# A change to a kernel

A Trainium2 kernel in raw Bass. Each change is traced through the code before it is run; then its result is given, and at the end why.

## The inputs

From the reference program:

~~~python
kernel_name = 'mk_flamingo_gated_d1_seqx_r4_7b8cae'
~~~

The reference program's inputs, by name, type and shape:

~~~text
x: float32 [4, 512, 512]
ctx_1024: float32 [4, 512, 256]
g_xattn: float32 [1]
g_ffn: float32 [1]
L0_xattn_Wq: float32 [128, 256]
L0_xattn_bq: float32 [128]
L0_xattn_Wk: float32 [128, 256]
L0_xattn_bk: float32 [128]
L0_ffn_weight: float32 [512, 512]
L0_ffn_gamma: float32 [512]
L0_ffn_beta: float32 [512]
L0_ffn_ln_weight: float32 [512]
L0_ffn_ln_bias: float32 [512]
~~~

## The kernel

This version passes the check below. Parts that the changes do not touch are left out, as marked.

~~~python
import concourse.bass as bass
from concourse import mybir
from contextlib import ExitStack
def flamingo_block_kernel(nc, x, x_t, ctx_t, g_xattn, g_ffn, wq_t, bq, wk_t, bk,
                          weight_t, gamma, beta, ln_weight, ln_bias_t, out):
    f32 = mybir.dt.float32
    f32r = mybir.dt.float32r
    ALU = mybir.AluOpType
    ACT = mybir.ActivationFunctionType
    AX = mybir.AxisListType
    P = 128
    B, L, N = x.shape
    C = ctx_t.shape[1]
    D = wq_t.shape[1]
    T = L // P
    KN = N // P
    KC = C // P
    EPS = 1e-5
    WARM = 7
    HALF = T // 2
    es = ExitStack()
    with es:
        def sb(name, shape, dt=f32):
            return es.enter_context(nc.sbuf_tensor(name, shape, dt))
        def pb(name, shape):
            return es.enter_context(nc.psum_tensor(name, shape, f32))
        def sem(name):
            return es.enter_context(nc.semaphore(name))
# ... lines 29 to 38 left out
        gain = sb("gain", [P, N])
# ... lines 40 to 47 left out
        w_max = sb("w_max", [P, 1])
        w_scale = sb("w_scale", [P, 1])
        ident = sb("ident", [P, P])
# ... lines 51 to 53 left out
        ctx_hi = sb("ctx_hi", [P, B - 1, KC, L], f32r)
        ctx_lo = sb("ctx_lo", [P, B - 1, KC, L], f32r)
        x_sb = sb("x_sb", [P, T, N])
        xt_raw = sb("xt_raw", [P, T, KN, P])
        xt_hi = sb("xt_hi", [P, T, KN, P], f32r)
        xt_lo = sb("xt_lo", [P, T, KN, P], f32r)
        q_hi = sb("q_hi", [P, L], f32r)
        q_lo = sb("q_lo", [P, L], f32r)
        q_hi_later = sb("q_hi_later", [P, B, L], f32r)
        q_lo_later = sb("q_lo_later", [P, B, L], f32r)
        k_hi = sb("k_hi", [P, B, L], f32r)
        k_lo = sb("k_lo", [P, B, L], f32r)
        neg_max = sb("neg_max", [P, T])
        row_sum = sb("row_sum", [P, T])
        row_inv = sb("row_inv", [P, T])
        prob = sb("prob", [P, T, L])
# ... lines 70 to 89 left out
        ps_score = [pb(f"ps_score{i}", [P, L]) for i in range(2)]
        ps_turn = [pb(f"ps_turn{i}", [P, L]) for i in range(2)]
        ps_y = [pb(f"ps_y{i}", [P, L]) for i in range(2)]
        ps_ffn = [pb(f"ps_ffn{i}", [P, N]) for i in range(2)]
# ... lines 94 to 103 left out
        xt_in = [sem(f"xt_in{t}") for t in range(T)]
        out_stored = [sem(f"out_stored{t}") for t in range(T)]
        ident_done = sem("ident_done")
        tanh_done = sem("tanh_done")
        sign_done = sem("sign_done")
        wmax_done = sem("wmax_done")
        scale_done = sem("scale_done")
        half_done = sem("half_done")
        lnb_done = sem("lnb_done")
        gain_done = sem("gain_done")
        shift_done = sem("shift_done")
        w_hi_done = sem("w_hi_done")
        w_lo_done = sem("w_lo_done")
        ctx_hi_done = [sem(f"ctx_hi_done{b}") for b in range(1, B)]
        ctx_lo_done = sem("ctx_lo_done")
        proj_ready = sem("proj_ready")
        proj_hi = sem("proj_hi")
        proj_lo = sem("proj_lo")
        q_moved = sem("q_moved")
        score_ready = sem("score_ready")
        pt_ready = sem("pt_ready")
        pt_hi_done = sem("pt_hi_done")
        pt_lo_done = sem("pt_lo_done")
        zt_ready = sem("zt_ready")
        zt_hi_done = sem("zt_hi_done")
# ... lines 129 to 131 left out
        ffn_evac = sem("ffn_evac")
# ... lines 133 to 143 left out
        later_zeroed = sem("later_zeroed")
# ... lines 145 to 149 left out
        rstd2_done = sem("rstd2_done")
# ... lines 151 to 158 left out
        prob_first = (ps_score[0], ps_score[1], ps_ffn[0], ps_y[1])
        prob_later = (ps_score[0], ps_score[1], ps_y[0], ps_y[1])
        proj_bank = (ps_ffn, ps_y, ps_ffn, ps_turn)
        halves = (slice(0, N // 2), slice(N // 2, N))
        half_bank = (ps_ffn[T % 2], ps_score[0])
        def is_first(b):
            return isinstance(b, int) and b == 0
        def prob_bank(b, t):
            return (prob_first if is_first(b) else prob_later)[t]
        def score_bank(b, t):
            return score_first[t] if is_first(b) else ps_score[t % 2]
        @block.sync
        def _(sp):
            def load_ctx(b):
                for k in range(KC):
                    sp.dma_start(ctx_sb[:, b, k, :], ctx_t[b, k * P:(k + 1) * P, :]).then_inc(ctx_in[b][k], 16)
            def load_xt(b, t):
                sp.dma_start(xt_raw[:, t, :, :], x_t[b, t, :, :, :]).then_inc(xt_in[t], 16)
            def load_x(b, t):
                sp.dma_start(x_sb[:, t, :], x[b, t * P:(t + 1) * P, :]).then_inc(x_in[t], 16)
            def store(b, t):
                sp.wait_ge(out_done, T * b + t + 1)
                sp.dma_start(out[b, t * P:(t + 1) * P, :], x1[:, t, :]).then_inc(out_stored[t], 16)
            for t in range(T):
                sp.sem_inc(out_stored[t], 16)
            sp.dma_start(wq_sb[:, :, :], wq_t.rearrange("(k p) d -> p k d", p=P)).then_inc(wq_in, 16)
            load_ctx(0)
            sp.dma_start(wk_sb[:, :, :], wk_t.rearrange("(k p) d -> p k d", p=P)).then_inc(wk_in, 16)
            load_ctx(1)
            for t in range(T):
# ... lines 189 to 193 left out
            for k in range(KN):
                sp.dma_start(w_raw[:, k, :], weight_t[k * P:(k + 1) * P, :]).then_inc(w_in[k], 16)
            for row, dst in ((ln_weight, ln_w), (gamma, gain), (beta, shift)):
                sp.dma_start(dst[:, :], row.rearrange("(a n) -> a n", a=1).broadcast_to([P, N]))\
                  .then_inc(rows_in, 16)
            def load_next(b, t):
                sp.wait_ge(x1_done, T * b + t + 1)
                load_x(b + 1, t)
                sp.wait_ge(xt_lo_done, T * b + t + 1)
                load_xt(b + 1, t)
            load_next(0, 0)
            sp.wait_ge(ffn_evac, 1)
            for to, frm in ((slice(0, P // 2), slice(P // 2, P)), (slice(P // 2, P), slice(0, P // 2))):
                sp.dma_start(h_swap[to, :], shift_h[frm, :]).then_inc(swap_in, 16)
            for t in range(1, T):
                load_next(0, t)
            store(0, 0)
            with sp.Fori(1, B - 1) as b:
                store(b - 1, 1)
                load_next(b, 0)
                store(b - 1, 2)
                load_next(b, 1)
                store(b - 1, T - 1)
                for t in range(2, T):
# ... lines 218 to 223 left out
            t = T - 1
            sp.wait_ge(last_out_done, 1)
            sp.dma_start(out[B - 1, (t - 1) * P:t * P, :], x1[:, t - 1, :]).then_inc(out_stored[t - 1], 16)
            for h, cols in enumerate(halves):
                sp.wait_ge(last_out_done, 2 + h)
                sp.dma_start(out[B - 1, t * P:(t + 1) * P, cols], x1[:, t, cols]).then_inc(last_stored, 16)
            sp.wait_ge(last_stored, 32)
            for t in range(T):
                sp.wait_ge(out_stored[t], 16 * (B + 1 if t < T - 1 else B))
        @block.tensor
        def _(pe):
            def project(b, j):
                if proj_bank[b] is ps_turn:
                    pe.wait_ge(exp_done, T)
                bank = proj_bank[b][j]
                if b == 0 or (b, j) == (1, 0):
                    for k in range(KC):
                        if j == 0:
                            pe.wait_ge(ctx_in[b][k], 16)
                        mm = pe.matmul(bank[:, :], (wq_sb, wk_sb)[j][:, k, :], ctx_sb[:, b, k, :],
                                       start=(k == 0), stop=(k == KC - 1))
                    mm.then_inc(proj_ready, 1)
                    return
                w_hi, w_lo = ((wq_hi, wq_lo), (wk_hi, wk_lo))[j]
                i = b - 1
                pe.wait_ge(w_lo_done, 2)
                pe.wait_ge(ctx_hi_done[i], 1)
                for n, (lhs, rhs) in enumerate(((w_hi, ctx_hi), (w_lo, ctx_hi), (w_hi, ctx_lo))):
                    if n == 2:
                        pe.wait_ge(ctx_lo_done, i + 1)
                    for k in range(KC):
                        mm = pe.matmul(bank[:, :], lhs[:, k, :], rhs[:, i, k, :],
                                       start=(n == 0 and k == 0), stop=(n == 2 and k == KC - 1))
                mm.then_inc(proj_ready, 1)
            def scores(b, t):
                if is_first(b):
                    if t == 0:
                        pe.wait_ge(proj_lo, 2)
                elif t == 0:
                    pe.wait_ge(q_moved, 2 * b)
                elif t >= 2:
                    pe.wait_ge(exp_done, T * b + t - 1)
                for i, (lhs, rhs) in enumerate(((q_hi, k_hi), (q_hi, k_lo), (q_lo, k_hi))):
                    mm = pe.matmul(score_bank(b, t)[:, :], lhs[:, t * P:(t + 1) * P], rhs[:, b, :],
                                   start=(i == 0), stop=(i == 2))
                mm.then_inc(score_ready, 1)
            def turn(bank, src, ready):
                for k in range(KN):
                    mm = pe.transpose(bank[:, k * P:(k + 1) * P], src[:, k * P:(k + 1) * P], ident[:, :])
                mm.then_inc(ready, 1)
            def turn_prob(b, t):
                pe.wait_ge(prob_done, T * b + t + 1)
                if is_first(b):
                    if t >= 2:
                        pe.wait_ge(proj_lo, (5, 4)[t - 2])
                elif t < 2:
                    pe.wait_ge(exp_done, T * b + t + 3)
                else:
                    pe.wait_ge(x1_done, T * (b - 1) + t + 1)
                turn(prob_bank(b, t), prob[:, t, :], pt_ready)
            def turn_ffn(b, t):
                pe.wait_ge(zw_done, T * b + t + 1)
                turn(ps_turn[t % 2], zw[:, t, :], zt_ready)
            def attend(b, t):
                if t == 0:
                    pe.wait_ge(pt_hi_done, T * (b + 1))
                    if not is_first(b):
                        pe.wait_ge(pt_lo_done, T * b + 3)
                pe.wait_ge(xt_hi_done, T * b + t + 1)
                if t >= 2:
                    pe.wait_ge(x1_done, T * b + t - 1)
                for i, (lhs, rhs) in enumerate(((xt_hi, pt_hi), (xt_lo, pt_hi), (xt_hi, pt_lo))):
                    if i == 1:
                        pe.wait_ge(xt_lo_done, T * b + t + 1)
                    if t == 0 and i == 2:
                        pe.wait_ge(pt_lo_done, T * (b + 1))
                    for k in range(KN):
                        mm = pe.matmul(ps_y[t % 2][:, :], lhs[:, t, k, :], rhs[:, k, :],
                                       start=(k == 0 and i == 0), stop=(k == KN - 1 and i == 2))
                mm.then_inc(y_ready, 1)
            def feed(b, t):
                pe.wait_ge(zt_hi_done, T * b + t + 1)
                pe.wait_ge(ffn_evac, T * b + max(t, 1))
                for i, lhs in enumerate((zt_hi, zt_lo)):
                    if i == 1:
                        pe.wait_ge(zt_lo_done, T * b + t + 1)
                    for k in range(KN):
                        mm = pe.matmul(ps_ffn[(t + 1) % 2][:, :], lhs[:, t % 2, k, :], w_sign[:, k, :],
                                       start=(k == 0 and i == 0), stop=(k == KN - 1 and i == 1))
                mm.then_inc(ffn_ready, 1)
            def back(b):
                scores(b + 1, 0)
                attend(b, 1)
                scores(b + 1, 1)
                turn_ffn(b, 0)
                attend(b, 2)
                turn_ffn(b, 1)
                scores(b + 1, 2)
                scores(b + 1, 3)
                feed(b, 0)
                attend(b, 3)
                turn_ffn(b, 2)
                turn_prob(b + 1, 0)
                turn_prob(b + 1, 1)
                turn_prob(b + 1, 2)
                feed(b, 1)
                turn_prob(b + 1, 3)
                feed(b, 2)
                turn_ffn(b, 3)
                attend(b + 1, 0)
                feed(b, 3)
            def last(b):
                attend(b, 1)
                attend(b, 2)
                turn_ffn(b, 0)
                attend(b, 3)
                turn_ffn(b, 1)
                feed(b, 0)
                turn_ffn(b, 2)
                feed(b, 1)
                turn_ffn(b, 3)
                feed(b, 2)
                t = T - 1
                pe.wait_ge(zt_lo_done, T * (b + 1))
                pe.wait_ge(ffn_evac, T * b + t)
                for h, cols in enumerate(halves):
                    for k in range(KN):
                        for i, lhs in enumerate((zt_hi, zt_lo)):
                            mm = pe.matmul(half_bank[h][:, cols], lhs[:, t % 2, k, :], w_sign[:, k, cols],
                                           start=(k == 0 and i == 0), stop=(k == KN - 1 and i == 1))
                    mm.then_inc(ffn_ready, 1)
            pe.wait_ge(later_zeroed, 2)
            for _ in range(WARM):
                pe.matmul(ps_score[0][:, :], q_hi_later[:, B - 1, :P], q_lo_later[:, B - 1, :],
                          start=True, stop=True)
            pe.wait_ge(wq_in, 16)
            project(0, 0)
            pe.wait_ge(wk_in, 16)
            project(0, 1)
            project(1, 0)
# ... lines 364 to 376 left out
            pe.wait_ge(sign_done, 1)
            pe.wait_ge(lnb_done, 2)
            for k in range(KN):
                mm = pe.matmul(ps_ffn[0][:, :], lnb[:, k, :], w_sign[:, k, :],
                               start=(k == 0), stop=(k == KN - 1))
            mm.then_inc(ffn_ready, 1)
            with pe.Fori(0, B - 1) as b:
                back(b)
            last(B - 1)
        @block.scalar
        def _(act):
            act.wait_ge(half_done, 1)
            nc.scalar.activation(table_in[:, :], neg_half[:, :], ACT.Tanh).then_inc(table_done, 1)
            act.wait_ge(table_done, 1)
            act.dma_start(bqk[:, 0:1], bq.rearrange("(p a) -> p a", a=1)).then_inc(bias_in, 16)
            act.dma_start(bqk[:, 1:2], bk.rearrange("(p a) -> p a", a=1)).then_inc(bias_in, 16)
            act.dma_start(gates[:, 0:1], g_xattn.rearrange("(a n) -> a n", a=1).broadcast_to([P, 1]))\
               .then_inc(gates_in, 16)
            act.dma_start(gates[:, 1:2], g_ffn.rearrange("(a n) -> a n", a=1).broadcast_to([P, 1]))\
               .then_inc(gates_in, 16)
            act.dma_start(lnb_col[:, :], ln_bias_t[:, :]).then_inc(gates_in, 16)
            def round_qk(b, j):
                dst = ((q_hi[:, :] if b == 0 else q_hi_later[:, b - 1, :]), k_hi[:, b, :])[j]
                act.wait_ge(proj_ready, 2 * b + j + 1)
                nc.scalar.activation(dst, proj_bank[b][j][:, :], ACT.Identity,
                                     bias=bqk[:, j:j + 1]).then_inc(proj_hi, 1)
            def round_ctx(b):
                for k in range(KC):
                    act.wait_ge(ctx_in[b][k], 16)
                nc.scalar.activation(ctx_hi[:, b - 1, :, :], ctx_sb[:, b, :, :], ACT.Copy)\
                         .then_inc(ctx_hi_done[b - 1], 1)
            def exps(b, t):
                act.wait_ge(max_done, T * b + t + 1)
                nc.scalar.activation(prob[:, t, :], score_bank(b, t)[:, :], ACT.Exp,
                                     bias=neg_max[:, t:t + 1], accum_out=row_sum[:, t:t + 1])\
                         .then_inc(exp_done, 1)
            def normalise(b, t):
                act.wait_ge(inv_done, T * b + t + 1)
                nc.scalar.activation(prob[:, t, :], prob[:, t, :], ACT.Copy,
                                     scale=row_inv[:, t:t + 1]).then_inc(prob_done, 1)
            def split_xt(b, t):
                act.wait_ge(xt_in[t], 16 * (b + 1))
                act.wait_ge(y_ready, T * (b - 1) + t + 1)
                nc.scalar.activation(xt_hi[:, t, :, :], xt_raw[:, t, :, :], ACT.Copy)\
                         .then_inc(xt_hi_done, 1)
            def stats_x(b, t):
                act.wait_ge(x_in[t], 16 * (b + 1))
                nc.scalar.activation(unread[:, 0, :], x_sb[:, t, :], ACT.Copy, scale=-1.0 / N,
                                     accum_out=neg_mean1[:, t:t + 1]).then_inc(mean1_done, 1)
                act.wait_ge(mean1_done, HALF * (b - 1) + t + 1)
                if t > 0:
                    act.wait_ge(square1_done, HALF * (b - 1) + t)
                nc.scalar.activation(unread[:, 1, :], x_sb[:, t, :], ACT.Square, bias=neg_mean1[:, t:t + 1],
                                     accum_out=sq_sum1[:, t:t + 1]).then_inc(square1_done, 1)
            def move_q(b):
                nc.scalar.activation(q_hi[:, :], q_hi_later[:, b, :], ACT.Copy).then_inc(q_moved, 1)
                nc.scalar.activation(q_lo[:, :], q_lo_later[:, b, :], ACT.Copy).then_inc(q_moved, 1)
            def bias_x(b):
                act.wait_ge(ln1_done, 2 * b + 1)
                for t in range(T):
                    nc.scalar.activation(x_sb[:, t, :], x_sb[:, t, :], ACT.Identity,
                                         bias=y_bias[:, t:t + 1]).then_inc(x_biased, 1)
            def turned_prob_hi(b, t):
                act.wait_ge(pt_ready, T * b + t + 1)
                nc.scalar.activation(pt_hi[:, :, t * P:(t + 1) * P],
                                     prob_bank(b, t)[:, :].rearrange("p (k m) -> p k m", k=KN), ACT.Copy)\
                         .then_inc(pt_hi_done, 1)
            def turned_ffn_hi(b, t):
                act.wait_ge(zt_ready, T * b + t + 1)
                nc.scalar.activation(zt_hi[:, t % 2, :, :],
                                     ps_turn[t % 2][:, :].rearrange("p (k m) -> p k m", k=KN), ACT.Copy)\
                         .then_inc(zt_hi_done, 1)
            def back(b):
                exps(b + 1, 0)
                stats_x(b + 1, 0)
                exps(b + 1, 1)
                normalise(b + 1, 0)
                turned_ffn_hi(b, 0)
                normalise(b + 1, 1)
                turned_ffn_hi(b, 1)
                exps(b + 1, 2)
                exps(b + 1, 3)
                move_q(b + 1)
                normalise(b + 1, 2)
                normalise(b + 1, 3)
                split_xt(b + 1, 0)
                turned_ffn_hi(b, 2)
                turned_prob_hi(b + 1, 0)
                turned_prob_hi(b + 1, 1)
                turned_prob_hi(b + 1, 2)
                stats_x(b + 1, 1)
                turned_prob_hi(b + 1, 3)
                split_xt(b + 1, 1)
                split_xt(b + 1, 2)
                turned_ffn_hi(b, 3)
                split_xt(b + 1, 3)
                bias_x(b + 1)
            for arrived, w, hi in ((wq_in, wq_sb, wq_hi), (wk_in, wk_sb, wk_hi)):
                act.wait_ge(arrived, 16)
                nc.scalar.activation(hi[:, :, :], w[:, :, :], ACT.Copy).then_inc(w_hi_done, 1)
            act.wait_ge(bias_in, 16 * 2)
            round_qk(0, 0)
            act.wait_ge(gates_in, 16 * 3)
            nc.scalar.activation(tanh_g[:, :], gates[:, :], ACT.Tanh).then_inc(tanh_done, 1)
            round_qk(0, 1)
            nc.scalar.activation(lnb[:, :, :P // 2], lnb_col[:, :].unsqueeze(2).broadcast_to([P, KN, P // 2]),
                                 ACT.Copy).then_inc(lnb_done, 1)
            round_qk(1, 0)
            round_ctx(2)
# ... lines 486 to 499 left out
            for k in range(KN):
                act.wait_ge(w_in[k], 16)
            nc.scalar.activation(w_sign[:, :, :], w_raw[:, :, :], ACT.Sign).then_inc(sign_done, 1)
            round_qk(3, 1)
            bias_x(0)
            act.wait_ge(xt_hi_done, HALF)
            for t in range(HALF, T):
                act.wait_ge(xt_in[t], 16)
                nc.scalar.activation(xt_hi[:, t, :, :], xt_raw[:, t, :, :], ACT.Copy).then_inc(xt_hi_done, 1)
            act.wait_ge(rows_in, 48)
            nc.scalar.activation(shift[:, :], shift[:, :], ACT.Copy, scale=tanh_g[:, 1:2])\
                     .then_inc(shift_done, 1)
            act.wait_ge(ffn_ready, 1)
            nc.scalar.activation(shift_h[:, :], ps_ffn[0][:, :], ACT.Copy).then_inc(ffn_evac, 1)
            with act.Fori(0, B - 1) as b:
                back(b)
            for t in range(T):
                turned_ffn_hi(B - 1, t)
        @block.vector
        def _(dve):
            def row_max(b, t):
                dve.wait_ge(score_ready, T * b + t + 1)
                nc.vector.tensor_reduce(neg_max[:, t:t + 1], score_bank(b, t)[:, :], AX.X, ALU.max,
                                        negate=True).then_inc(max_done, 1)
            def invert(b, t):
                dve.wait_ge(exp_done, T * b + t + 1)
                nc.vector.reciprocal(row_inv[:, t:t + 1], row_sum[:, t:t + 1]).then_inc(inv_done, 1)
            def rest_qk(b, j):
                dst = ((q_lo[:, :] if b == 0 else q_lo_later[:, b - 1, :]), k_lo[:, b, :])[j]
                hi = ((q_hi[:, :] if b == 0 else q_hi_later[:, b - 1, :]), k_hi[:, b, :])[j]
                dve.wait_ge(proj_hi, 2 * b + j + 1)
                nc.vector.scalar_tensor_tensor(out=dst, in0=proj_bank[b][j][:, :], scalar=bqk[:, j:j + 1],
                                               in1=hi.bitcast(f32), op0=ALU.add, op1=ALU.subtract)\
                         .then_inc(proj_lo, 1)
            def round_ctx(b):
                for k in range(KC):
                    dve.wait_ge(ctx_in[b][k], 16)
                nc.vector.tensor_copy(ctx_hi[:, b - 1, :, :], ctx_sb[:, b, :, :]).then_inc(ctx_hi_done[b - 1], 1)
            def stats_x(b, tiles):
                for t in tiles:
                    dve.wait_ge(x_in[t], 16 * (b + 1))
                    nc.vector.bn_stats(st1[:, t, :], x_sb[:, t, :]).then_inc(stat1, 1)
                dve.drain()
                for t in tiles:
                    nc.vector.bn_aggr(mv1[:, t, :], st1[:, t, :]).then_inc(stat1, 1)
            def var_x(b):
                first = is_first(b)
                cols = slice(0 if first else HALF, T)
                if not first:
                    dve.wait_ge(square1_done, HALF * b)
                    nc.vector.tensor_scalar(var1[:, :HALF], sq_sum1[:, :HALF], 1.0 / N, EPS,
                                            ALU.mult, ALU.add).then_inc(var1_done, 1)
                dve.wait_ge(stat1, 2 * T + 2 * HALF * b)
                nc.vector.tensor_scalar(var1[:, cols], mv1[:, cols, 1], EPS, None, ALU.add)\
                         .then_inc(var1_done, 1)
            def scale_x(b):
                first = is_first(b)
                cols = slice(0 if first else HALF, T)
                dve.wait_ge(rstd1_done, b + 1)
                nc.vector.tensor_scalar(y_scale[:, :], rstd1[:, :], tanh_g[:, 0:1], None, ALU.mult)\
                         .then_inc(scale1_done, 1)
                dve.wait_ge(scale1_done, b + 1)
                if not first:
                    nc.vector.tensor_tensor(y_bias[:, :HALF], neg_mean1[:, :HALF], y_scale[:, :HALF],
                                            ALU.mult).then_inc(ln1_done, 1)
                nc.vector.scalar_tensor_tensor(out=y_bias[:, cols], in0=mv1[:, cols, 0], scalar=-1.0,
                                               in1=y_scale[:, cols], op0=ALU.mult, op1=ALU.mult)\
                         .then_inc(ln1_done, 1)
            def add_y(b, t):
                dve.wait_ge(out_stored[t], 16 * (b + 1))
                dve.wait_ge(x_biased, T * b + t + 1)
                dve.wait_ge(y_ready, T * b + t + 1)
                nc.vector.scalar_tensor_tensor(out=x1[:, t, :], in0=ps_y[t % 2][:, :],
                                               scalar=y_scale[:, t:t + 1], in1=x_sb[:, t, :],
                                               op0=ALU.mult, op1=ALU.add).then_inc(x1_done, 1)
            def mean_x1(b, t):
                dve.wait_ge(x1_done, T * b + t + 1)
                nc.vector.bn_stats(st2[:, t, :], x1[:, t, :]).then_inc(stat2, 1)
                dve.drain()
                nc.vector.bn_aggr(mv2[:, t, :], st2[:, t, :]).then_inc(stat2, 1)
            def centre(b, t):
                dve.wait_ge(stat2, STAT2 * b + 2 * t + 2 + t // HALF)
                nc.vector.scalar_tensor_tensor(out=zw[:, t, :], in0=x1[:, t, :], scalar=mv2[:, t, 0:1],
                                               in1=ln_w[:, :], op0=ALU.subtract, op1=ALU.mult)\
                         .then_inc(zw_done, 1)
            def var_both(b, half):
                cols = slice(half * HALF, (half + 1) * HALF)
                nc.vector.tensor_scalar(var2[:, cols], mv2[:, cols, 1], 1.0 + EPS, EPS * EPS,
                                        ALU.mult, ALU.add).then_inc(stat2, 1)
            def turned_prob_lo(b, t):
                dve.wait_ge(pt_hi_done, T * b + t + 1)
                cols = slice(t * P, (t + 1) * P)
                nc.vector.tensor_tensor(pt_lo[:, :, cols], prob_bank(b, t)[:, :].rearrange("p (k m) -> p k m", k=KN),
                                        pt_hi[:, :, cols].bitcast(f32), ALU.subtract).then_inc(pt_lo_done, 1)
            def turned_ffn_lo(b, t):
                dve.wait_ge(zt_hi_done, T * b + t + 1)
                nc.vector.tensor_tensor(zt_lo[:, t % 2, :, :],
                                        ps_turn[t % 2][:, :].rearrange("p (k m) -> p k m", k=KN),
                                        zt_hi[:, t % 2, :, :].bitcast(f32), ALU.subtract).then_inc(zt_lo_done, 1)
            def scale_ffn(b, t):
                dve.wait_ge(ffn_ready, 1 + T * b + t + 1)
                if t % HALF == 0:
                    dve.wait_ge(rstd2_done, 2 * b + t // HALF + 1)
                if t >= 2:
                    dve.wait_ge(out_done, T * b + t - 1)
                nc.vector.scalar_tensor_tensor(out=ffn[:, t % 2, :], in0=ps_ffn[(t + 1) % 2][:, :],
                                               scalar=rstd2[:, t:t + 1], in1=gain[:, :],
                                               op0=ALU.mult, op1=ALU.mult).then_inc(ffn_evac, 1)
            def back(b, weight):
                row_max(b + 1, 0)
                if weight:
                    weight_max(2)
                else:
                    mean_x1(b, 0)
                    centre(b, 0)
                add_y(b, 1)
                invert(b + 1, 0)
                row_max(b + 1, 1)
                mean_x1(b, 1)
                centre(b, 1)
                invert(b + 1, 1)
                var_both(b, 0)
                if weight:
                    weight_max(3)
                    dve.wait_ge(wmax_done, KN)
                    nc.vector.tensor_reduce(w_max[:, :], w_maxes[:, :], AX.X, ALU.max).then_inc(wmax_done, 1)
                turned_ffn_lo(b, 0)
                add_y(b, 2)
                row_max(b + 1, 2)
                turned_ffn_lo(b, 1)
                row_max(b + 1, 3)
                mean_x1(b, 2)
                invert(b + 1, 2)
                centre(b, 2)
                invert(b + 1, 3)
                stats_x(b + 1, (2,))
                add_y(b, 3)
                mean_x1(b, 3)
                turned_ffn_lo(b, 2)
                scale_ffn(b, 0)
                turned_prob_lo(b + 1, 0)
                centre(b, 3)
                var_both(b, 1)
                turned_prob_lo(b + 1, 1)
                turned_prob_lo(b + 1, 2)
                turned_prob_lo(b + 1, 3)
                stats_x(b + 1, (3,))
                var_x(b + 1)
                scale_ffn(b, 1)
                turned_ffn_lo(b, 3)
                scale_x(b + 1)
                scale_ffn(b, 2)
                add_y(b + 1, 0)
                scale_ffn(b, 3)
            def weight_max(k):
                dve.wait_ge(w_in[k], 16)
                nc.vector.tensor_reduce(w_maxes[:, k:k + 1], w_raw[:, k, :], AX.X, ALU.max,
                                        apply_absolute_value=True).then_inc(wmax_done, 1)
            def last(b):
                mean_x1(b, 0)
                centre(b, 0)
                add_y(b, 1)
                mean_x1(b, 1)
                centre(b, 1)
                var_both(b, 0)
                add_y(b, 2)
                turned_ffn_lo(b, 0)
                mean_x1(b, 2)
                centre(b, 2)
                add_y(b, 3)
                turned_ffn_lo(b, 1)
                mean_x1(b, 3)
                centre(b, 3)
                var_both(b, 1)
                scale_ffn(b, 0)
                turned_ffn_lo(b, 2)
                scale_ffn(b, 1)
                turned_ffn_lo(b, 3)
                scale_ffn(b, 2)
                t = T - 2
                dve.wait_ge(ffn_evac, 1 + T * b + t + 1)
                dve.wait_ge(x1b_done, T * b + t + 1)
                nc.vector.tensor_tensor(x1[:, t, :], x1[:, t, :], ffn[:, t % 2, :], ALU.add)\
                         .then_inc(last_out_done, 1)
                t = T - 1
                for h, cols in enumerate(halves):
                    dve.wait_ge(ffn_ready, 1 + T * b + t + 1 + h)
                    nc.vector.scalar_tensor_tensor(out=ffn[:, 2, cols], in0=half_bank[h][:, cols],
                                                   scalar=rstd2[:, t:t + 1], in1=gain[:, cols],
                                                   op0=ALU.mult, op1=ALU.mult).then_inc(ffn_evac, 1)
                dve.wait_ge(x1b_done, T * b + t + 1)
                for h, cols in enumerate(halves):
                    dve.wait_ge(ffn_evac, 1 + T * b + t + 1 + h)
                    nc.vector.tensor_tensor(x1[:, t, cols], x1[:, t, cols], ffn[:, 2, cols], ALU.add)\
                             .then_inc(last_out_done, 1)
            nc.vector.memset(q_lo_later[:, B - 1, :].bitcast(f32), 0.0).then_inc(later_zeroed, 1)
            for j, (w, hi, lo) in enumerate(((wq_sb, wq_hi, wq_lo), (wk_sb, wk_hi, wk_lo))):
                dve.wait_ge(w_hi_done, j + 1)
                nc.vector.tensor_tensor(lo[:, :, :], w[:, :, :], hi[:, :, :].bitcast(f32), ALU.subtract)\
                         .then_inc(w_lo_done, 1)
            dve.wait_ge(bias_in, 16 * 2)
            round_ctx(1)
# ... lines 702 to 718 left out
            rest_qk(2, 1)
            for t in range(T):
                turned_prob_lo(0, t)
            dve.wait_ge(tanh_done, 1)
            scale_x(0)
            rest_qk(3, 0)
            dve.wait_ge(proj_lo, 2 * 2)
            dve.wait_ge(later_zeroed, 2)
            nc.vector.tensor_copy(q_hi[:, :], q_hi_later[:, 0, :]).then_inc(q_moved, 1)
            nc.vector.tensor_copy(q_lo[:, :], q_lo_later[:, 0, :]).then_inc(q_moved, 1)
            rest_qk(3, 1)
            add_y(0, 0)
            weight_max(1)
            mean_x1(0, 0)
            dve.wait_ge(rows_in, 48)
            centre(0, 0)
            back(0, True)
            with dve.Fori(1, B - 1) as b:
                back(b, False)
            last(B - 1)
        @block.gpsimd
        def _(pool):
            def split_xt(b, t):
                pool.wait_ge(xt_hi_done, T * b + t + 1)
                nc.gpsimd.tensor_tensor(xt_lo[:, t, :, :], xt_raw[:, t, :, :],
                                        xt_hi[:, t, :, :].bitcast(f32), ALU.subtract).then_inc(xt_lo_done, 1)
            def rest_ctx(b):
                pool.wait_ge(ctx_hi_done[b - 1], 1)
                nc.gpsimd.tensor_tensor(ctx_lo[:, b - 1, :, :], ctx_sb[:, b, :, :],
                                        ctx_hi[:, b - 1, :, :].bitcast(f32), ALU.subtract)\
                         .then_inc(ctx_lo_done, 1)
            def add_shift(b, t):
                pool.wait_ge(zw_done, T * b + t + 1)
                nc.gpsimd.tensor_tensor(x1[:, t, :], x1[:, t, :], shift[:, :], ALU.add).then_inc(x1b_done, 1)
            def add_ffn(b, t):
                pool.wait_ge(ffn_evac, 1 + T * b + t + 1)
                pool.wait_ge(x1b_done, T * b + t + 1)
                nc.gpsimd.tensor_tensor(x1[:, t, :], x1[:, t, :], ffn[:, t % 2, :], ALU.add)\
                         .then_inc(out_done, 1)
            def power1(b):
                pool.wait_ge(var1_done, 2 * b + 1)
                nc.gpsimd.tensor_tensor(rstd1[:, :], var1[:, :], neg_half[:, :], ALU.pow)\
                         .then_inc(rstd1_done, 1)
            def power2(b, half):
                pool.wait_ge(stat2, STAT2 * b + (half + 1) * (2 * HALF + 1))
                cols = slice(half * HALF, (half + 1) * HALF)
                nc.gpsimd.tensor_tensor(rstd2[:, cols], var2[:, cols], neg_half[:, cols], ALU.pow)\
                         .then_inc(rstd2_done, 1)
            def back(b):
                add_shift(b, 0)
                add_shift(b, 1)
                power2(b, 0)
                split_xt(b + 1, 0)
                add_shift(b, 2)
                add_ffn(b, 0)
                add_shift(b, 3)
                power2(b, 1)
                power1(b + 1)
                split_xt(b + 1, 1)
                add_ffn(b, 1)
                split_xt(b + 1, 2)
                add_ffn(b, 2)
                split_xt(b + 1, 3)
                add_ffn(b, 3)
            def last(b):
                add_shift(b, 0)
                add_shift(b, 1)
                power2(b, 0)
                add_shift(b, 2)
                power2(b, 1)
                add_ffn(b, 0)
                add_ffn(b, 1)
                add_shift(b, 3)
            nc.gpsimd.memset(neg_half[:, :], -0.5).then_inc(half_done, 1)
            nc.gpsimd.memset(q_hi_later[:, B - 1, :].bitcast(f32), 0.0).then_inc(later_zeroed, 1)
            nc.gpsimd.memset(ident[:, :], 0.0).then_inc(ident_done, 1)
            pool.wait_ge(ident_done, 1)
            nc.gpsimd.affine_select(out=ident[:, :], in_=ident[:, :], compare_op=ALU.not_equal, fill=1.0,
                                    base=0, pattern=[[-1, P]], channel_multiplier=1).then_inc(ident_done, 1)
            rest_ctx(1)
            rest_ctx(2)
            pool.wait_ge(lnb_done, 1)
            nc.gpsimd.tensor_tensor(lnb[:, :, P // 2:], lnb_col[:, :].unsqueeze(2).broadcast_to([P, KN, P // 2]),
                                    lnb[:, :, :P // 2].bitcast(f32), ALU.subtract).then_inc(lnb_done, 1)
            rest_ctx(3)
            for t in range(HALF):
                pool.wait_ge(xt_in[t], 16)
                nc.gpsimd.tensor_copy(xt_hi[:, t, :, :], xt_raw[:, t, :, :]).then_inc(xt_hi_done, 1)
                split_xt(0, t)
                if t == 0:
                    pool.wait_ge(half_done, 1)
                    power1(0)
            for t in range(HALF, T):
                split_xt(0, t)
            pool.wait_ge(ffn_evac, 1)
            pool.wait_ge(swap_in, 32)
            nc.gpsimd.tensor_tensor(shift_h[:, :], shift_h[:, :], h_swap[:, :], ALU.add).then_inc(shift_done, 1)
            pool.wait_ge(wmax_done, KN + 1)
            nc.gpsimd.partition_all_reduce(w_scale[:, :], w_max[:, :], P, bass.bass_isa.ReduceOp.max)\
                     .then_inc(scale_done, 1)
            pool.wait_ge(scale_done, 1)
            pool.wait_ge(tanh_done, 1)
            nc.gpsimd.tensor_tensor(w_scale[:, :], w_scale[:, :], tanh_g[:, 1:2], ALU.mult)\
                     .then_inc(scale_done, 1)
            pool.wait_ge(rows_in, 48)
            pool.wait_ge(scale_done, 2)
            nc.gpsimd.tensor_tensor(gain[:, :], gain[:, :], w_scale[:, 0:1].broadcast_to([P, N]), ALU.mult)\
                     .then_inc(gain_done, 1)
            pool.wait_ge(gain_done, 1)
            pool.wait_ge(shift_done, 2)
            nc.gpsimd.tensor_tensor(shift_h[:, :], shift_h[:, :], gain[:, :], ALU.mult).then_inc(shift_done, 1)
            pool.wait_ge(shift_done, 3)
            nc.gpsimd.tensor_tensor(shift[:, :], shift[:, :], shift_h[:, :], ALU.add).then_inc(shift_done, 1)
            pool.wait_ge(shift_done, 4)
            with pool.Fori(0, B - 1) as b:
                back(b)
            last(B - 1)
def kernel(x, ctx_1024, g_xattn, g_ffn, L0_xattn_Wq, L0_xattn_bq, L0_xattn_Wk, L0_xattn_bk,
           L0_ffn_weight, L0_ffn_gamma, L0_ffn_beta, L0_ffn_ln_weight, L0_ffn_ln_bias):
    import numpy as _np
    import concourse.bacc as _bacc
    from concourse import mybir as _mybir
    from concourse.bass_utils import run_bass_kernel_spmd as _run
    x = _np.asarray(x)
    B, L, N = x.shape
    P = 128
    x_t = x.reshape(B, L // P, P, N // P, P).transpose(0, 1, 4, 3, 2)
    feeds = {
        "x": x,
        "x_t": x_t,
        "ctx_t": _np.asarray(ctx_1024).transpose(0, 2, 1),
        "g_xattn": g_xattn,
        "g_ffn": g_ffn,
        "wq_t": _np.asarray(L0_xattn_Wq).T,
        "bq": L0_xattn_bq,
        "wk_t": _np.asarray(L0_xattn_Wk).T,
        "bk": L0_xattn_bk,
        "weight_t": _np.asarray(L0_ffn_weight).T,
        "gamma": L0_ffn_gamma,
        "beta": L0_ffn_beta,
        "ln_weight": L0_ffn_ln_weight,
        "ln_bias_t": _np.asarray(L0_ffn_ln_bias).reshape(N // P, P).T,
    }
    nc = _bacc.Bacc("TRN2", target_bir_lowering=False, num_devices=1)
    arrays, args = {}, []
    for name, a in feeds.items():
        a = _np.ascontiguousarray(a)
        arrays[f"in_{name}_dram"] = a
        args.append(nc.dram_tensor(f"in_{name}_dram", a.shape, _mybir.dt.from_np(a.dtype),
                                   kind="ExternalInput").ap())
    out = nc.dram_tensor("out_dram", (B, L, N), _mybir.dt.from_np(x.dtype), kind="ExternalOutput").ap()
    flamingo_block_kernel(nc, *args, out)
    r = _run(nc, [arrays], core_ids=[0])
    return r.results[0]["out_dram"]
~~~

## The check

Each version is built for the chip and then run in the instruction-level simulator with its race detector on. The run must end, and the outputs must be finite and agree with the reference within bounds. A version can fail by a data race, a semaphore race, a deadlock, NaN or inf, wrong values, a read of memory that it has not written, or a refusal by the build. The simulator fills memory that was never written with NaN and refuses most reads of bytes that still belong to an earlier tile.

## Change 1, to the kernel above

~~~diff
--- before.py
+++ after.py
@@ -57,10 +57,8 @@
         xt_raw = sb("xt_raw", [P, T, KN, P])
         xt_hi = sb("xt_hi", [P, T, KN, P], f32r)
         xt_lo = sb("xt_lo", [P, T, KN, P], f32r)
-        q_hi = sb("q_hi", [P, L], f32r)
-        q_lo = sb("q_lo", [P, L], f32r)
-        q_hi_later = sb("q_hi_later", [P, B, L], f32r)
-        q_lo_later = sb("q_lo_later", [P, B, L], f32r)
+        q_hi = sb("q_hi", [P, B, L], f32r)
+        q_lo = sb("q_lo", [P, B, L], f32r)
         k_hi = sb("k_hi", [P, B, L], f32r)
         k_lo = sb("k_lo", [P, B, L], f32r)
         neg_max = sb("neg_max", [P, T])
@@ -107,6 +105,7 @@
         tanh_done = sem("tanh_done")
         sign_done = sem("sign_done")
         wmax_done = sem("wmax_done")
+        max_spread = sem("max_spread")
         scale_done = sem("scale_done")
         half_done = sem("half_done")
         lnb_done = sem("lnb_done")
@@ -119,7 +118,6 @@
         proj_ready = sem("proj_ready")
         proj_hi = sem("proj_hi")
         proj_lo = sem("proj_lo")
-        q_moved = sem("q_moved")
         score_ready = sem("score_ready")
         pt_ready = sem("pt_ready")
         pt_hi_done = sem("pt_hi_done")
@@ -162,7 +160,7 @@
         halves = (slice(0, N // 2), slice(N // 2, N))
         half_bank = (ps_ffn[T % 2], ps_score[0])
         def is_first(b):
-            return isinstance(b, int) and b == 0
+            return b == 0
         def prob_bank(b, t):
             return (prob_first if is_first(b) else prob_later)[t]
         def score_bank(b, t):
@@ -208,7 +206,7 @@
             for t in range(1, T):
                 load_next(0, t)
             store(0, 0)
-            with sp.Fori(1, B - 1) as b:
+            for b in range(1, B - 1):
                 store(b - 1, 1)
                 load_next(b, 0)
                 store(b - 1, 2)
@@ -256,15 +254,12 @@
                                        start=(n == 0 and k == 0), stop=(n == 2 and k == KC - 1))
                 mm.then_inc(proj_ready, 1)
             def scores(b, t):
-                if is_first(b):
-                    if t == 0:
-                        pe.wait_ge(proj_lo, 2)
-                elif t == 0:
-                    pe.wait_ge(q_moved, 2 * b)
-                elif t >= 2:
+                if t == 0:
+                    pe.wait_ge(proj_lo, 2 * (b + 1))
+                if not is_first(b) and t >= 2:
                     pe.wait_ge(exp_done, T * b + t - 1)
                 for i, (lhs, rhs) in enumerate(((q_hi, k_hi), (q_hi, k_lo), (q_lo, k_hi))):
-                    mm = pe.matmul(score_bank(b, t)[:, :], lhs[:, t * P:(t + 1) * P], rhs[:, b, :],
+                    mm = pe.matmul(score_bank(b, t)[:, :], lhs[:, b, t * P:(t + 1) * P], rhs[:, b, :],
                                    start=(i == 0), stop=(i == 2))
                 mm.then_inc(score_ready, 1)
             def turn(bank, src, ready):
@@ -304,6 +299,8 @@
             def feed(b, t):
                 pe.wait_ge(zt_hi_done, T * b + t + 1)
                 pe.wait_ge(ffn_evac, T * b + max(t, 1))
+                if is_first(b) and t == 1:
+                    pe.wait_ge(scale_done, 1)
                 for i, lhs in enumerate((zt_hi, zt_lo)):
                     if i == 1:
                         pe.wait_ge(zt_lo_done, T * b + t + 1)
@@ -311,6 +308,11 @@
                         mm = pe.matmul(ps_ffn[(t + 1) % 2][:, :], lhs[:, t % 2, k, :], w_sign[:, k, :],
                                        start=(k == 0 and i == 0), stop=(k == KN - 1 and i == 1))
                 mm.then_inc(ffn_ready, 1)
+            def spread_max():
+                pe.wait_ge(wmax_done, KN + 1)
+                pe.wait_ge(ffn_evac, 1)
+                pe.transpose(ps_ffn[0][:, :P], w_max[:, 0:1].broadcast_to([P, P]), ident[:, :])\
+                  .then_inc(max_spread, 1)
             def back(b):
                 scores(b + 1, 0)
                 attend(b, 1)
@@ -320,6 +322,8 @@
                 turn_ffn(b, 1)
                 scores(b + 1, 2)
                 scores(b + 1, 3)
+                if is_first(b):
+                    spread_max()
                 feed(b, 0)
                 attend(b, 3)
                 turn_ffn(b, 2)
@@ -354,7 +358,7 @@
                     mm.then_inc(ffn_ready, 1)
             pe.wait_ge(later_zeroed, 2)
             for _ in range(WARM):
-                pe.matmul(ps_score[0][:, :], q_hi_later[:, B - 1, :P], q_lo_later[:, B - 1, :],
+                pe.matmul(ps_score[0][:, :], q_hi[:, B - 1, :P], q_lo[:, B - 1, :],
                           start=True, stop=True)
             pe.wait_ge(wq_in, 16)
             project(0, 0)
@@ -380,7 +384,7 @@
                 mm = pe.matmul(ps_ffn[0][:, :], lnb[:, k, :], w_sign[:, k, :],
                                start=(k == 0), stop=(k == KN - 1))
             mm.then_inc(ffn_ready, 1)
-            with pe.Fori(0, B - 1) as b:
+            for b in range(B - 1):
                 back(b)
             last(B - 1)
         @block.scalar
@@ -396,7 +400,7 @@
                .then_inc(gates_in, 16)
             act.dma_start(lnb_col[:, :], ln_bias_t[:, :]).then_inc(gates_in, 16)
             def round_qk(b, j):
-                dst = ((q_hi[:, :] if b == 0 else q_hi_later[:, b - 1, :]), k_hi[:, b, :])[j]
+                dst = (q_hi, k_hi)[j][:, b, :]
                 act.wait_ge(proj_ready, 2 * b + j + 1)
                 nc.scalar.activation(dst, proj_bank[b][j][:, :], ACT.Identity,
                                      bias=bqk[:, j:j + 1]).then_inc(proj_hi, 1)
@@ -428,9 +432,6 @@
                     act.wait_ge(square1_done, HALF * (b - 1) + t)
                 nc.scalar.activation(unread[:, 1, :], x_sb[:, t, :], ACT.Square, bias=neg_mean1[:, t:t + 1],
                                      accum_out=sq_sum1[:, t:t + 1]).then_inc(square1_done, 1)
-            def move_q(b):
-                nc.scalar.activation(q_hi[:, :], q_hi_later[:, b, :], ACT.Copy).then_inc(q_moved, 1)
-                nc.scalar.activation(q_lo[:, :], q_lo_later[:, b, :], ACT.Copy).then_inc(q_moved, 1)
             def bias_x(b):
                 act.wait_ge(ln1_done, 2 * b + 1)
                 for t in range(T):
@@ -456,7 +457,6 @@
                 turned_ffn_hi(b, 1)
                 exps(b + 1, 2)
                 exps(b + 1, 3)
-                move_q(b + 1)
                 normalise(b + 1, 2)
                 normalise(b + 1, 3)
                 split_xt(b + 1, 0)
@@ -511,7 +511,7 @@
                      .then_inc(shift_done, 1)
             act.wait_ge(ffn_ready, 1)
             nc.scalar.activation(shift_h[:, :], ps_ffn[0][:, :], ACT.Copy).then_inc(ffn_evac, 1)
-            with act.Fori(0, B - 1) as b:
+            for b in range(B - 1):
                 back(b)
             for t in range(T):
                 turned_ffn_hi(B - 1, t)
@@ -525,8 +525,8 @@
                 dve.wait_ge(exp_done, T * b + t + 1)
                 nc.vector.reciprocal(row_inv[:, t:t + 1], row_sum[:, t:t + 1]).then_inc(inv_done, 1)
             def rest_qk(b, j):
-                dst = ((q_lo[:, :] if b == 0 else q_lo_later[:, b - 1, :]), k_lo[:, b, :])[j]
-                hi = ((q_hi[:, :] if b == 0 else q_hi_later[:, b - 1, :]), k_hi[:, b, :])[j]
+                dst = (q_lo, k_lo)[j][:, b, :]
+                hi = (q_hi, k_hi)[j][:, b, :]
                 dve.wait_ge(proj_hi, 2 * b + j + 1)
                 nc.vector.scalar_tensor_tensor(out=dst, in0=proj_bank[b][j][:, :], scalar=bqk[:, j:j + 1],
                                                in1=hi.bitcast(f32), op0=ALU.add, op1=ALU.subtract)\
@@ -598,6 +598,8 @@
                                         zt_hi[:, t % 2, :, :].bitcast(f32), ALU.subtract).then_inc(zt_lo_done, 1)
             def scale_ffn(b, t):
                 dve.wait_ge(ffn_ready, 1 + T * b + t + 1)
+                if b == 0 and t == 0:
+                    dve.wait_ge(gain_done, 1)
                 if t % HALF == 0:
                     dve.wait_ge(rstd2_done, 2 * b + t // HALF + 1)
                 if t >= 2:
@@ -605,9 +607,9 @@
                 nc.vector.scalar_tensor_tensor(out=ffn[:, t % 2, :], in0=ps_ffn[(t + 1) % 2][:, :],
                                                scalar=rstd2[:, t:t + 1], in1=gain[:, :],
                                                op0=ALU.mult, op1=ALU.mult).then_inc(ffn_evac, 1)
-            def back(b, weight):
+            def back(b):
                 row_max(b + 1, 0)
-                if weight:
+                if is_first(b):
                     weight_max(2)
                 else:
                     mean_x1(b, 0)
@@ -619,7 +621,7 @@
                 centre(b, 1)
                 invert(b + 1, 1)
                 var_both(b, 0)
-                if weight:
+                if is_first(b):
                     weight_max(3)
                     dve.wait_ge(wmax_done, KN)
                     nc.vector.tensor_reduce(w_max[:, :], w_maxes[:, :], AX.X, ALU.max).then_inc(wmax_done, 1)
@@ -628,6 +630,9 @@
                 row_max(b + 1, 2)
                 turned_ffn_lo(b, 1)
                 row_max(b + 1, 3)
+                if is_first(b):
+                    dve.wait_ge(max_spread, 1)
+                    nc.vector.tensor_reduce(w_scale[:, :], ps_ffn[0][:, :P], AX.X, ALU.max).then_inc(scale_done, 1)
                 mean_x1(b, 2)
                 invert(b + 1, 2)
                 centre(b, 2)
@@ -692,7 +697,7 @@
                     dve.wait_ge(ffn_evac, 1 + T * b + t + 1 + h)
                     nc.vector.tensor_tensor(x1[:, t, cols], x1[:, t, cols], ffn[:, 2, cols], ALU.add)\
                              .then_inc(last_out_done, 1)
-            nc.vector.memset(q_lo_later[:, B - 1, :].bitcast(f32), 0.0).then_inc(later_zeroed, 1)
+            nc.vector.memset(q_lo[:, B - 1, :].bitcast(f32), 0.0).then_inc(later_zeroed, 1)
             for j, (w, hi, lo) in enumerate(((wq_sb, wq_hi, wq_lo), (wk_sb, wk_hi, wk_lo))):
                 dve.wait_ge(w_hi_done, j + 1)
                 nc.vector.tensor_tensor(lo[:, :, :], w[:, :, :], hi[:, :, :].bitcast(f32), ALU.subtract)\
@@ -722,19 +727,14 @@
             dve.wait_ge(tanh_done, 1)
             scale_x(0)
             rest_qk(3, 0)
-            dve.wait_ge(proj_lo, 2 * 2)
-            dve.wait_ge(later_zeroed, 2)
-            nc.vector.tensor_copy(q_hi[:, :], q_hi_later[:, 0, :]).then_inc(q_moved, 1)
-            nc.vector.tensor_copy(q_lo[:, :], q_lo_later[:, 0, :]).then_inc(q_moved, 1)
             rest_qk(3, 1)
             add_y(0, 0)
             weight_max(1)
             mean_x1(0, 0)
             dve.wait_ge(rows_in, 48)
             centre(0, 0)
-            back(0, True)
-            with dve.Fori(1, B - 1) as b:
-                back(b, False)
+            for b in range(B - 1):
+                back(b)
             last(B - 1)
         @block.gpsimd
         def _(pool):
@@ -767,7 +767,8 @@
             def back(b):
                 add_shift(b, 0)
                 add_shift(b, 1)
-                power2(b, 0)
+                if b > 0:
+                    power2(b, 0)
                 split_xt(b + 1, 0)
                 add_shift(b, 2)
                 add_ffn(b, 0)
@@ -790,7 +791,7 @@
                 add_ffn(b, 1)
                 add_shift(b, 3)
             nc.gpsimd.memset(neg_half[:, :], -0.5).then_inc(half_done, 1)
-            nc.gpsimd.memset(q_hi_later[:, B - 1, :].bitcast(f32), 0.0).then_inc(later_zeroed, 1)
+            nc.gpsimd.memset(q_hi[:, B - 1, :].bitcast(f32), 0.0).then_inc(later_zeroed, 1)
             nc.gpsimd.memset(ident[:, :], 0.0).then_inc(ident_done, 1)
             pool.wait_ge(ident_done, 1)
             nc.gpsimd.affine_select(out=ident[:, :], in_=ident[:, :], compare_op=ALU.not_equal, fill=1.0,
@@ -813,9 +814,7 @@
             pool.wait_ge(ffn_evac, 1)
             pool.wait_ge(swap_in, 32)
             nc.gpsimd.tensor_tensor(shift_h[:, :], shift_h[:, :], h_swap[:, :], ALU.add).then_inc(shift_done, 1)
-            pool.wait_ge(wmax_done, KN + 1)
-            nc.gpsimd.partition_all_reduce(w_scale[:, :], w_max[:, :], P, bass.bass_isa.ReduceOp.max)\
-                     .then_inc(scale_done, 1)
+            power2(0, 0)
             pool.wait_ge(scale_done, 1)
             pool.wait_ge(tanh_done, 1)
             nc.gpsimd.tensor_tensor(w_scale[:, :], w_scale[:, :], tanh_g[:, 1:2], ALU.mult)\
@@ -830,7 +829,7 @@
             pool.wait_ge(shift_done, 3)
             nc.gpsimd.tensor_tensor(shift[:, :], shift[:, :], shift_h[:, :], ALU.add).then_inc(shift_done, 1)
             pool.wait_ge(shift_done, 4)
-            with pool.Fori(0, B - 1) as b:
+            for b in range(B - 1):
                 back(b)
             last(B - 1)
 def kernel(x, ctx_1024, g_xattn, g_ffn, L0_xattn_Wq, L0_xattn_bq, L0_xattn_Wk, L0_xattn_bk,
~~~

### Trace

1. The diff in order.
- Buffers: `q_hi_later`/`q_lo_later` go, and `q_hi`/`q_lo` become `[P, B, L]`.
- Semaphores: `max_spread` is added and `q_moved` removed.
- `is_first` becomes `b == 0`; every `Fori` becomes a Python `range`.
- `scores`: t == 0 waits on `proj_lo, 2 * (b + 1)`; lhs gains index b.
- `feed`: an extra `scale_done` wait for b 0, t 1.
- `spread_max`: a transpose of broadcast `w_max` into `ps_ffn[0][:, :P]`.
- Warm-up reads slot B-1 of the new q buffers, and the memsets move there.
- ACT: `move_q` removed. DVE: two copies and two waits removed.
- DVE: `gain_done` wait in `scale_ffn(0, 0)`; reduce of `ps_ffn[0]` into `w_scale`.
- Pool: `power2(0, 0)` moves ahead of the gain chain; `partition_all_reduce` goes.

2. Sizes. `weight_max` runs up to k = 3 before `wait_ge(wmax_done, KN)`, so KN = 4. `prob_first` has four entries, so T = 4. `proj_bank` has four entries, so B = 4. SBUF shrinks. PSUM stays at eight banks. The semaphore count is unchanged: one in, one out.

3. Unrolling. `back` runs for b = 0, 1, 2 on PE, ACT, DVE and Pool, and SP's loop trips are b = 1, 2, as before. Does `is_first` change meaning anywhere inside `back(0)`? `scores`, `turn_prob` and `turned_prob_hi` are called there with b + 1 ≥ 1. `attend(0, 1..3)` consults `is_first` only at t == 0. `var_x` and `scale_x` get b + 1. Only the newly added tests fire at b = 0. DVE's old `weight` flag was true exactly for b = 0, so nothing shifts.

4. q contents. `round_qk(b, 0)` writes `q_hi[:, b, :]` and `rest_qk(b, 0)` writes `q_lo[:, b, :]`. `scores(1, 0)` needs q and k of batch 1, which are the third and fourth `proj_lo` increments if the order is (0,0), (0,1), (1,0), (1,1). Part of that order is in left-out lines, but `rest_qk` waits `proj_hi, 2 * b + j + 1`, and `turn_prob` uses `proj_lo` 5 for ps_ffn[0] (projection 2,0) and 4 for ps_y[1] (projection 1,1). Those numbers agree with that order. Trips: batch 1 waits 4, batch 2 waits 6, batch 3 waits 8. The total is 8, so the last wait can be met.

5. What else did `q_moved` order? For batch 1 the DVE copies came after all `turned_prob_lo(0, t)`. `scores(1, 0)` overwrites ps_score[0], which is `prob_first[0]`. Value 4 of `proj_lo` may come before those reads end. Can PE then overwrite the bank too soon? `add_y(0, 0)` needs `y_ready` 1, and no printed call but `attend(b + 1, 0)` covers t = 0, so `attend(0, 0)` must sit in the left-out prologue on PE. It executes `wait_ge(pt_hi_done, 4)` and `wait_ge(pt_lo_done, T * (b + 1))` = 4. PE is in program order, so both engines' reads of ps_score[0] and ps_score[1] are over by `scores(1, 0)` and `scores(1, 1)`.

6. The same question for ps_turn[0], which holds projection (3, 0). The old wait came after `rest_qk(3, 0)`. Now `turn_ffn(0, 0)` waits `zw_done` 1 from `centre(0, 0)`, which DVE issues after both `rest_qk(3, 0)` and `rest_qk(3, 1)`. The Trainium skill describes the VectorE queue as strict FIFO, and `centre` itself follows a drain in `mean_x1(0, 0)`. ACT's read came before `proj_hi`, on which `rest_qk` waited. The bank is free.

7. Later trips. Formerly `move_q(1)` placed `scores(2, 0)` after `exps(1, 3)`. ps_score[0] then holds `turn_prob(1, 0)`, written after `exp_done` 7. `attend(1, 0)` ends back(0) and waits `pt_hi_done` 8 and `pt_lo_done` 8, so ps_score[0] and [1] are drained before back(1) starts. `neg_max` rewritten by `row_max(2, 0)` follows `score_ready` 9, behind PE's wait on `exp_done` 8 in `turn_prob(1, 1)`. Trip b = 2 repeats this with 12. No q overwrite remains, since each batch owns its slot.

8. Warm-up slot. Formerly index B-1 = 3 was never rewritten; now `round_qk(3, 0)` writes `q_hi[:, 3, :]`. Does this collide with the memset or the warm matmuls? PE waits `later_zeroed` 2, then runs the warm matmuls, then the projections. `round_qk(3, 0)` waits `proj_ready` 7, after them on PE. `rest_qk(3, 0)` follows `proj_hi`. The chain memset, warm read, overwrite is ordered.

9. `spread_max` operands. `w_max[:, 0:1].broadcast_to([P, P])` is fp32 `[128, 128]` with free step 0; partitions still come from dim 0. The output is fp32 in one bank, like the transposes of `prob`. Output [i, j] = w_max[j], so every partition receives all 128 maxima, and the reduce along X gives the global maximum. `tensor_reduce` reads one PSUM operand and writes SBUF, legal on VectorE. `w_max` is complete at `wmax_done` 5: four tile increments, then the fifth after `wait_ge(wmax_done, KN)`.

10. Bank ps_ffn[0]. ACT's `shift_h` copy increments `ffn_evac` to 1 and `spread_max` waits for it. DVE reads after `max_spread` 1. The next writer is `feed(0, 1)`, bank (1 + 1) % 2 = 0, which waits `scale_done` 1. In between, `feed(0, 0)` writes ps_ffn[1], a different bank. No same-bank overlap arises.

11. Deadlock check on the new cycle. PE before `spread_max` needs `exp_done` 6, `zw_done` 2 and `x1_done` 1. DVE supplies `row_max(1, 0)`, `row_max(1, 1)`, `centre(0, 1)` and the fifth `wmax_done` before it reaches `wait_ge(max_spread, 1)`. Its preceding `row_max(1, 3)` needs `score_ready` 8, from `scores(1, 3)`, ahead of `spread_max` on PE. `turned_ffn_lo(0, 1)` needs ACT's `turned_ffn_hi(0, 1)`, fed by `turn_ffn(0, 1)`, also ahead. `stats_x(1, 0)` on ACT needs SP's first `load_next`, which needs `x1_done` 1 and `xt_lo_done` 1. All progress.

12. Pool. `power2(0, 0)` waits `stat2` 0 + 1 * 5 = 5: two means (4) plus `var_both(0, 0)`, all before DVE's `max_spread` wait. Then `scale_done` 1 arrives from DVE, `scale_done` 2 from Pool, then `gain_done` 1. DVE's `scale_ffn(0, 0)` waits `gain_done` 1, whose needs lie earlier in DVE's order. That wait matters because `rstd2_done` no longer implies that gain is scaled; the added line covers it. `back(0)` skips `power2(0, 0)`, so `rstd2_done` stays at two per batch.

13. Semaphore use. `scale_done` gets one DVE increment, then one Pool increment that waited for the first, so a wait on 1 has one possible source. `max_spread` has one increment and one wait. Every printed wait on `q_moved` went with its increments. Left-out lines could name a removed tensor; the printed code no longer does.

14. Weighing. No fault was found. The riskiest access is DVE's read of ps_ffn[0] between `spread_max` and `feed(0, 1)`, closed by `if is_first(b) and t == 1: pe.wait_ge(scale_done, 1)`. Next is the dropped ordering of `q_moved`, closed by the `pt_lo_done` wait in `attend`. The remaining doubt is builder treatment of the step-0 transpose operand. The forecast is a pass.

Verdict before the run: it passes the check (chance of passing: 87 in 100).

### Result

The version passed the check. It also gave the right result on a Trainium2 chip.

## Why change 1 passed

A near version failed with a data race:

~~~text
RaceCondition: Single-core race (core 0)
READ(gain) without proper synchronization with prior op WRITE(gain) which is Pool instruction #24, but this READ is only synchronized with Pool instructions through #22.
Prior Instruction I-1683 :  PL TensorTensor wait:S[scale_done]>=2 out=[dt.float32@gain_set:[[512, 128], [1, 512]]] in=[dt.float32@gain_set:[[512, 128], [1, 512]], dt.float32@w_scale_set:[[1, 128], [0, 512]]] op=AluOpType.mult  update:S[gain_done]++1
[cut]
~~~

From that version to this one:

~~~diff
--- before.py
+++ after.py
@@ -599,4 +599,6 @@
             def scale_ffn(b, t):
                 dve.wait_ge(ffn_ready, 1 + T * b + t + 1)
+                if b == 0 and t == 0:
+                    dve.wait_ge(gain_done, 1)
                 if t % HALF == 0:
                     dve.wait_ge(rstd2_done, 2 * b + t // HALF + 1)
~~~

The easiest place to break is DVE's read of `gain` in `scale_ffn(0, 0)`. In the kernel before the change, Pool ran `power2(0, 0)` inside `back(0)`, after the whole gain chain and `pool.wait_ge(shift_done, 4)`. DVE's wait `rstd2_done` >= 1 therefore also implied a scaled `gain`. The change moves `power2(0, 0)` ahead of `pool.wait_ge(scale_done, 1)` and skips it in the loop with `if b > 0`, so `rstd2_done` 1 can come before the `gain` write. The added `dve.wait_ge(gain_done, 1)` restores the order. It can be met: DVE's reduce into `w_scale` gives `scale_done` 1 earlier in DVE's own order.

The near version lacks only that wait. Its message names a READ of `gain` against I-1683, the Pool multiply that waits `scale_done` >= 2 and increments `gain_done`. That write is Pool instruction #24, and the read is ordered only through #22. In the printed order `power2(0, 0)`, the `w_scale` multiply and the `gain` multiply follow one another, so #22 is likely `power2(0, 0)`; the reader is not named, likely `scale_ffn(0, 0)`.

The deciding rule comes from code and message: a wait orders only what precedes its increment. The near version on a chip: not run.

The trace in hindsight. The forecast was right. Step 12 decided it: it saw that `rstd2_done` "no longer implies that gain is scaled" and closed it with the added wait. Step 14 nevertheless ranked ps_ffn[0] as riskiest; the near run shows the `gain` wait was needed.

Two small slips. Step 7 says that `attend(1, 0)` "ends back(0)"; on PE `feed(0, 3)` still follows it, which does not change the ordering shown there. Step 11 makes `stats_x(1, 0)` depend on the whole of SP's first `load_next`, and so on `xt_lo_done` 1 as well as `x1_done` 1. In `load_next`, `load_x` is issued after `x1_done` alone; the `xt_lo_done` wait comes after it and gates only `load_xt`. The conclusion stands.

Steps 4 and 5 rested partly on left-out prologue lines, inferred from the printed counts. The pass, in the simulator and on the chip, settles the step-0 transpose operand for this kernel.

To carry over. When an instruction is moved earlier on its engine, check each wait on its semaphore for other writes that the old position also covered, and see that each of those that the waiting engine later reads or overwrites is still covered by a wait, as `gain_done` does here.
